# A change to a kernel

A Trainium2 kernel in Tile. Each change is traced through the code before it is run; then its result is given, and at the end why.

## The reference

~~~python
import numpy as np
import jax
import jax.numpy as jnp
def _softmax(x, axis=-1):
    return jax.nn.softmax(x, axis=axis)
def _gelu(x):
    return jax.nn.gelu(x, approximate=True)
def _silu(x):
    return jax.nn.silu(x)
def _sigmoid(x):
    return jax.nn.sigmoid(x)
def _layernorm(x, axis=-1, eps=1e-05):
    m = jnp.mean(x, axis=axis, keepdims=True)
    v = jnp.var(x, axis=axis, keepdims=True)
    return (x - m) / jnp.sqrt(v + eps)
def _scatter_add(tgt, idx, src, axis=0):
    return tgt.at[idx].add(src)
def _segment_sum(src, seg, n):
    return jax.ops.segment_sum(src, seg, n)
kernel_name = 'mk_recurrent_d1_jaxref_r4_6749d9'
def setup_inputs(seed: int=0):
    np.random.seed(seed)
    _w = jnp.asarray
    def _L0_attn_setup():
        import jax, jax.numpy as jnp
        import numpy as np
        D_MODEL = 512
        N_HEADS = 16
        HEAD_DIM = D_MODEL // N_HEADS
        SCALE = HEAD_DIM ** (-0.5)
        key = jax.random.key(seed)
        ks = jax.random.split(key, 9)
        B, L, D = (4, 1024, D_MODEL)
        s = 1.0 / np.sqrt(D)
        inp = {'x': jax.random.normal(ks[0], (B, L, D), dtype=jnp.float32)}
        inp['Wq'] = jax.random.normal(ks[1], (D, D), dtype=jnp.float32) * s
        inp['bq'] = jnp.zeros((D,), dtype=jnp.float32)
        inp['Wk'] = jax.random.normal(ks[2], (D, D), dtype=jnp.float32) * s
        inp['bk'] = jnp.zeros((D,), dtype=jnp.float32)
        inp['Wv'] = jax.random.normal(ks[3], (D, D), dtype=jnp.float32) * s
        inp['bv'] = jnp.zeros((D,), dtype=jnp.float32)
        inp['Wo'] = jax.random.normal(ks[4], (D, D), dtype=jnp.float32) * s
        inp['bo'] = jnp.zeros((D,), dtype=jnp.float32)
        return inp
    _L0_attn_in = _L0_attn_setup()
    def _L0_ffn_setup():
        import jax, jax.numpy as jnp
        import numpy as np
        HIDDEN = 512
        INTER = 2048
        SCALE = 64.0
        def fwht(x):
            orig_shape = x.shape
            n = orig_shape[-1]
            x = x.reshape(-1, n)
            h = 1
            while h < n:
                x = x.reshape(-1, n // (2 * h), 2, h)
                a, b = (x[:, :, 0, :], x[:, :, 1, :])
                x = jnp.stack([a + b, a - b], axis=2).reshape(-1, n)
                h *= 2
            return (x / jnp.sqrt(jnp.asarray(n, x.dtype))).reshape(orig_shape)
        key = jax.random.key(seed)
        ks = jax.random.split(key, 8)
        inp = jax.random.normal(ks[0], (4, 512, HIDDEN), dtype=jnp.float32)
        SU_ug = jnp.where(jax.random.bernoulli(ks[1], 0.5, (HIDDEN,)), 1.0, -1.0).astype(jnp.float32)
        SU_dp = jnp.where(jax.random.bernoulli(ks[2], 0.5, (INTER,)), 1.0, -1.0).astype(jnp.float32)
        Wscale_ug = jax.random.uniform(ks[3], (2 * INTER,), jnp.float32, 0.5, 1.5)
        Wscale_dp = jax.random.uniform(ks[4], (HIDDEN,), jnp.float32, 0.5, 1.5)
        W_up = jax.random.normal(ks[5], (INTER, HIDDEN), dtype=jnp.float32) * 0.02
        W_gate = jax.random.normal(ks[6], (INTER, HIDDEN), dtype=jnp.float32) * 0.02
        W_down = jax.random.normal(ks[7], (HIDDEN, INTER), dtype=jnp.float32) * 0.02
        return {'input': inp, 'SU_ug': SU_ug, 'SU_dp': SU_dp, 'Wscale_ug': Wscale_ug, 'Wscale_dp': Wscale_dp, 'W_up': W_up, 'W_gate': W_gate, 'W_down': W_down}
    _L0_ffn_in = _L0_ffn_setup()
    _d = {'L0_attn_x': _L0_attn_in['x'], 'L0_attn_Wq': _L0_attn_in['Wq'], 'L0_attn_bq': _L0_attn_in['bq'], 'L0_attn_Wk': _L0_attn_in['Wk'], 'L0_attn_bk': _L0_attn_in['bk'], 'L0_attn_Wv': _L0_attn_in['Wv'], 'L0_attn_bv': _L0_attn_in['bv'], 'L0_attn_Wo': _L0_attn_in['Wo'], 'L0_attn_bo': _L0_attn_in['bo'], 'L0_ffn_SU_ug': _L0_ffn_in['SU_ug'], 'L0_ffn_SU_dp': _L0_ffn_in['SU_dp'], 'L0_ffn_Wscale_ug': _L0_ffn_in['Wscale_ug'], 'L0_ffn_Wscale_dp': _L0_ffn_in['Wscale_dp'], 'L0_ffn_W_up': _L0_ffn_in['W_up'], 'L0_ffn_W_gate': _L0_ffn_in['W_gate'], 'L0_ffn_W_down': _L0_ffn_in['W_down']}
    _x0 = _d['L0_attn_x']
    _d['L0_attn_x'] = jax.random.normal(jax.random.fold_in(jax.random.key(seed), 1), (8, 512, 512), dtype=_x0.dtype)
    del _x0
    return _d
def reference(L0_attn_x, L0_attn_Wq, L0_attn_bq, L0_attn_Wk, L0_attn_bk, L0_attn_Wv, L0_attn_bv, L0_attn_Wo, L0_attn_bo, L0_ffn_SU_ug, L0_ffn_SU_dp, L0_ffn_Wscale_ug, L0_ffn_Wscale_dp, L0_ffn_W_up, L0_ffn_W_gate, L0_ffn_W_down):
    def _L0_attn_ref(x, Wq, bq, Wk, bk, Wv, bv, Wo, bo):
        import jax, jax.numpy as jnp
        import numpy as np
        D_MODEL = 512
        N_HEADS = 16
        HEAD_DIM = D_MODEL // N_HEADS
        SCALE = HEAD_DIM ** (-0.5)
        B, L, D = x.shape
        H, Hd = (N_HEADS, HEAD_DIM)
        q = jnp.einsum('bld,ed->ble', x, Wq) + bq
        k = jnp.einsum('bld,ed->ble', x, Wk) + bk
        v = jnp.einsum('bld,ed->ble', x, Wv) + bv
        phi_q = jax.nn.elu(q) + 1.0
        phi_k = jax.nn.elu(k) + 1.0
        phi_q = phi_q.reshape(B, L, H, Hd)
        phi_k = phi_k.reshape(B, L, H, Hd)
        v = v.reshape(B, L, H, Hd)
        kv_sum = jnp.cumsum(phi_k * v, axis=1)
        context = (phi_q * kv_sum).reshape(B, L, D) * SCALE
        return jnp.einsum('bld,ed->ble', context, Wo) + bo
    def _L0_ffn_ref(input, SU_ug, SU_dp, Wscale_ug, Wscale_dp, W_up, W_gate, W_down):
        import jax, jax.numpy as jnp
        import numpy as np
        HIDDEN = 512
        INTER = 2048
        SCALE = 64.0
        def fwht(x):
            orig_shape = x.shape
            n = orig_shape[-1]
            x = x.reshape(-1, n)
            h = 1
            while h < n:
                x = x.reshape(-1, n // (2 * h), 2, h)
                a, b = (x[:, :, 0, :], x[:, :, 1, :])
                x = jnp.stack([a + b, a - b], axis=2).reshape(-1, n)
                h *= 2
            return (x / jnp.sqrt(jnp.asarray(n, x.dtype))).reshape(orig_shape)
        n = SU_ug.shape[0]
        x = input.reshape(-1, n)
        x = fwht(x * SU_ug) / SCALE
        x_up = x @ W_up.T * (Wscale_ug[:INTER] * SCALE)
        x_gate = x @ W_gate.T * (Wscale_ug[INTER:] * SCALE)
        x = jax.nn.silu(x_gate) * x_up
        x = fwht(x * SU_dp) / SCALE
        x = x @ W_down.T * (Wscale_dp * SCALE)
        return x.reshape(input.shape)
    x = L0_attn_x
    xn = _layernorm(x, axis=-1)
    s = _L0_attn_ref(xn, L0_attn_Wq, L0_attn_bq, L0_attn_Wk, L0_attn_bk, L0_attn_Wv, L0_attn_bv, L0_attn_Wo, L0_attn_bo)
    g = _silu(_L0_ffn_ref(xn, L0_ffn_SU_ug, L0_ffn_SU_dp, L0_ffn_Wscale_ug, L0_ffn_Wscale_dp, L0_ffn_W_up, L0_ffn_W_gate, L0_ffn_W_down))
    x = x + s * g
    return x
_drawn_inputs = setup_inputs
def setup_inputs(seed=0):
    import zlib
    import numpy as np
    out = dict(_drawn_inputs(seed))
    spreads = {'L0_attn_bq': (0.0, 0.305),
     'L0_attn_bk': (0.0, 0.281),
     'L0_attn_bv': (0.0, 0.1),
     'L0_attn_bo': (0.0, 0.8)}
    factors = {}
    for name, (base, spread) in spreads.items():
        noise = np.random.default_rng([zlib.crc32(name.encode()), seed]).standard_normal(out[name].shape)
        drawn = base * np.exp(spread * noise) if base else spread * noise
        out[name] = jnp.asarray(drawn.astype(out[name].dtype))
    for name, factor in factors.items():
        out[name] = (out[name] * factor).astype(out[name].dtype)
    return out
~~~

## The kernel

This version passes the check below. Parts that the changes do not touch are left out, as marked.

~~~python
from contextlib import ExitStack, contextmanager
import concourse.bass as bass
import concourse.tile as tile
from concourse import mybir
from concourse.masks import make_identity
from concourse._compat import with_exitstack
F32 = mybir.dt.float32
AF = mybir.ActivationFunctionType
ALU = mybir.AluOpType
PSUM = bass.MemoryType.PSUM
DRAM = bass.MemoryType.DRAM
P1, P2, P7, P3, P4, P5, P6 = range(7)
# ... lines 13 to 28 left out
):
    nc = tc.nc
    P = 128
    B, L, D = x.shape
    FF = wup_t.shape[1]
    KD = D // P
    NT = L // P
    NF = FF // P
    NG = NF // 2
    NU = NG // 2
    H = L // 2
    EPS = 1e-5
    QSCALE = 32 ** -0.5
    const = ctx.enter_context(tc.tile_pool(name="const", bufs=1))
    xop = ctx.enter_context(tc.tile_pool(name="xop", bufs=1))
    hop = ctx.enter_context(tc.tile_pool(name="hop", bufs=2))
    wpool = ctx.enter_context(tc.tile_pool(name="wpool", bufs=4))
    xin = ctx.enter_context(tc.tile_pool(name="xin", bufs=1))
    t8 = ctx.enter_context(tc.tile_pool(name="t8", bufs=6))
    snap = ctx.enter_context(tc.tile_pool(name="snap", bufs=6))
    small = ctx.enter_context(tc.tile_pool(name="small", bufs=2))
    ps = ctx.enter_context(tc.tile_pool(name="ps", bufs=2, space=PSUM))
    dram = ctx.enter_context(tc.tile_pool(name="dram", bufs=1, space=DRAM))
    @contextmanager
    def background(behind=150):
        at = tc.cur_priority
        tc.cur_priority = at + behind
        yield
        tc.cur_priority = at
    cols_sb = const.tile([P, cols.shape[1]], F32, tag="cols", name="cols_sb")
    offs = {}
    at = 0
    for name, n in (
        ("bq", KD), ("bk", KD), ("bv", KD), ("su_ug", KD),
        ("su_dp", NF), ("w_up", NF), ("w_gate", NF),
    ):
        offs[name] = at
# ... lines 66 to 73 stand in the diff
    su_ug = const.tile([P, KD], F32, tag="su_ug", name="su_ug")
    su_dp = const.tile([P, NF], F32, tag="su_dp", name="su_dp")
    def load_x(b, t=None, parts=1):
        if t is None:
            t = xin.tile([P, 3, 7, P], F32, tag="x", name=f"x_{b}")
            t = t.rearrange("p c s e -> p (c s e)")[:, : NT * D].rearrange("p (n d) -> p n d", n=NT)
        n = NT // parts
        for i in range(0, NT, n):
# ... lines 82 to 85 left out
    def layernorm(b, xt, parts=1):
        n = NT // parts
        for i in range(0, NT, n):
            mv = small.tile([P, n, 2], F32, tag="mv", name=f"mv_{b}_{i}")
            for t in range(n):
                st = small.tile([P, 6], F32, tag="st", name=f"st_{b}_{i}_{t}")
# ... lines 92 to 102 left out
    def transposed(b, xt, xo):
        s = b % 2
        for t in range(NT):
            pt = ps.tile([P, KD, P], F32, tag="t", name=f"pt_{b}_{t}")
# ... lines 107 to 110 left out
            if s == 0:
                nc.scalar.copy(o[:, P1 : P2 + 1], pt.rearrange("p (h j) t -> p h j t", h=2))
            else:
                b12, b22 = pt[:, 0:2], pt[:, 2:4]
                nc.scalar.copy(o[:, P3], b22)
                nc.vector.tensor_tensor(o[:, P5], b12, o[:, P1], ALU.subtract)
                nc.vector.tensor_tensor(o[:, P6], b22, o[:, P5], ALU.subtract)
                nc.vector.tensor_tensor(o[:, P7], o[:, P3], b12, ALU.subtract)
        if s == 1:
            o = xo[:, :, 0:4]
            nc.vector.tensor_tensor(o[:, P4], o[:, P2], o[:, P6], ALU.subtract)
    def inner_tokens(xo):
        nc.vector.tensor_tensor(xo[:, :, P5], xo[:, :, P7], xo[:, :, P1], ALU.subtract)
        nc.vector.tensor_tensor(xo[:, :, P6], xo[:, :, P3], xo[:, :, P5], ALU.subtract)
        nc.vector.tensor_tensor(xo[:, :, P4], xo[:, :, P2], xo[:, :, P6], ALU.subtract)
    def inner_t3(xo, factors):
        for i in factors:
            nc.vector.tensor_tensor(xo[:, i, P7], xo[:, i, P3], xo[:, i, P7], ALU.subtract)
    def encode_tokens(eng, o):
        eng.tensor_tensor(o[..., P5, :], o[..., P7, :], o[..., P1, :], ALU.subtract)
        eng.tensor_tensor(o[..., P6, :], o[..., P3, :], o[..., P5, :], ALU.subtract)
# ... lines 132 to 141 stand in the diff
        return wpool.tile([P, 2, 7, P], F32, tag="w", name=f"w_{name}")
    def keep_w(name, w):
        d = dram.tile([P, 2 * 7 * P], F32, tag=f"d_{name}", name=f"d_{name}")
        nc.sync.dma_start(d, w.rearrange("p j s e -> p (j s e)"))
# ... lines 146 to 157 stand in the diff
        for a in range(2):
            tiles = src[:, c0 + a * dc : c0 + a * dc + P].rearrange("(n p) e -> p n e", p=P)
            for b in range(2):
                n = n0 + b * dn
# ... lines 162 to 167 stand in the diff
        d = inner[u][:, :, ("gate", "up").index(m)]
        def store(c, t):
            nc.sync.dma_start(d[:, :, c, :], t)
        store(P1, w0[:, 0])
        store(P2, w0[:, 1])
        store(P4, w1[:, 1])
        t = xin.tile([P, 3, 7, P], F32, tag="x", name=f"s_{m}_{u}")
        nc.vector.tensor_tensor(t[:, 0], w1[:, 0], w1[:, 1], ALU.add)
        store(P5, t[:, 0])
        nc.vector.tensor_tensor(t[:, 1], t[:, 0], w0[:, 0], ALU.subtract)
        store(P6, t[:, 1])
        nc.vector.tensor_tensor(t[:, 2], w0[:, 1], t[:, 1], ALU.subtract)
        store(P3, t[:, 2])
        def s3():
            with background():
                nc.vector.tensor_tensor(t[:, 0], w0[:, 0], w1[:, 0], ALU.subtract)
                store(P7, t[:, 0])
        at(7, s3)
    agenda = []
    now = [0, 0]
    def at(place, fn):
        agenda.append((now[0] + place, now[1], fn))
        now[1] += 1
    def advance(n):
        now[0] += n
        while agenda and min(agenda)[0] < now[0]:
            step = min(agenda, key=lambda e: e[:2])
            agenda.remove(step)
            step[2]()
    def drain():
# ... lines 198 to 208 stand in the diff
                    start=(first and k == 0), stop=(k == n - 1), skip_group_check=True,
                )
        def snapshot(what, i):
# ... lines 212 to 274 stand in the diff
        sums = {}
        def product(p, i, first):
            for lane in range(2):
                nc.tensor.matmul(
                    p[:, lane], w[:, lane, i, :], x[:, i, :],
                    start=(first and lane == 0), stop=True, skip_group_check=True,
                )
        def read(what, m, q):
            s = snap.tile([P, 2, H], F32, tag="s", name=f"{what}_{name}")
            if add is None:
                nc.scalar.copy(s, px)
            else:
                nc.vector.tensor_tensor(s, px, add[:, m, :, q], ALU.add)
            return s
        def p1():
            product(px, P1, True)
            sums["a"] = read("sa", 0, 0)
        def p2():
            product(py, P2, True)
            nc.vector.tensor_tensor(out[:, 0, :, 0], sums["a"], py, ALU.add)
        def p7():
            product(pz, P7, True)
        def p6():
            product(px, P6, False)
            sums["b"] = read("sb", 1, 0)
        def p5():
            product(px, P5, False)
            sums["c"] = read("sc", 1, 1)
            nc.vector.tensor_tensor(out[:, 1, :, 1], sums["c"], pz, ALU.add)
        def p3():
            product(px, P3, False)
            if add is None:
                nc.scalar.copy(out[:, 0, :, 1], px)
            else:
                nc.vector.tensor_tensor(out[:, 0, :, 1], px, add[:, 0, :, 1], ALU.add)
        def p4():
            product(pz, P4, False)
            nc.vector.tensor_tensor(out[:, 1, :, 0], sums["b"], pz, ALU.add)
            if done:
                done()
        for place, fn in ((0, p1), (2, p2), (3, p7), (4, p6), (8, p5), (12, p3), (13, p4)):
# ... lines 316 to 319 left out
    def attention(p, xo, get_w):
        co = hop.tile([P, 2, 7, L], F32, tag="h", name=f"co_{p}")
        def project(m, g, then):
# ... lines 323 to 325 left out
            def whole(px):
                nc.scalar.activation(r[:, 0, 1], px, AF.Identity, bias=b[0])
                then(r)
# ... lines 329 to 338 left out
        def heads(g):
# ... lines 340 to 343 left out
            def with_v(v):
                k = phi["k"]
                for h in range(2):
                    nc.gpsimd.tensor_tensor(v[:, h], v[:, h], k[:, h], ALU.mult)
                    for s in range(2):
                        nc.vector.tensor_tensor_scan(
                            k[:, h, s], ones.to_broadcast([P, L]), v[:, h, s], 0.0, ALU.mult, ALU.add
                        )
            def with_q(q):
                k = phi["k"]
                elu_plus_one(q, f"q_{p}_{g}")
                for h in range(2):
                    nc.vector.scalar_tensor_tensor(
                        co[:, g, h : h + 3 : 2, :], k[:, h], QSCALE, q[:, h], ALU.mult, ALU.mult
                    )
                encode_tokens(nc.gpsimd, co[:, g])
            project("k", g, with_k)
            project("v", g, with_v)
            project("q", g, with_q)
        for g in range(2):
# ... lines 364 to 390 stand in the diff
        def with_gate(px):
            nc.scalar.activation(g[:, 0, 0], g[:, 0, 0], AF.Silu, scale=col("w_gate", f))
            nc.scalar.activation(g[:, 0, 1], px, AF.Silu, scale=col("w_gate", f))
            nc.scalar.activation(g[:, 1], g[:, 1], AF.Silu, scale=col("w_gate", f + NG))
        group(
            f"gate_{p}_{f}", [w[:, 0], w[:, 1]], x_rhs(xo),
            (g[:, 0, 0], g[:, 1, 0], g[:, 1, 1]), with_gate,
        )
        return g
    def up(p, f, g, xo, ho, get_w):
        w = get_w("up", f)
        r = t8.tile([P, 2, 2, L], F32, tag="t", name=f"u_{p}_{f}")
        def with_up(px):
            nc.gpsimd.tensor_tensor(ho[:, P1], g[:, 0, 0], r[:, 0, 0], ALU.mult)
            nc.vector.tensor_tensor(ho[:, P7], g[:, 0, 1], px, ALU.mult)
            nc.gpsimd.tensor_tensor(ho[:, P2 : P3 + 1 : 2], g[:, 1], r[:, 1], ALU.mult)
            encode_tokens(nc.gpsimd, ho)
        group(
            f"up_{p}_{f}", [w[:, 0], w[:, 1]], x_rhs(xo),
            (r[:, 0, 0], r[:, 1, 0], r[:, 1, 1]), with_up,
        )
    def hidden_unit(p, u, xo, ho, get_w, last):
        def new(name):
            return t8.tile([P, 2, 2, 2, H], F32, tag="t", name=f"{name}_{p}_{u}")
        def outer(i, out, add=None, done=None):
            w = get_w("gu", (u, i))
            block_product(f"gu_{p}_{u}_{i}", w, xo[:, i], out, add, done)
        def whole(t, lane):
            return t[:, :, lane].rearrange("p m q t -> p m (q t)")
        def sub(eng, c, a, b):
            eng.tensor_tensor(ho[:, :, c], ho[:, :, a], ho[:, :, b], ALU.subtract)
        def gated(t, a, s, eng):
            g = whole(t, 0)
            for m in range(2):
                nc.scalar.activation(g[:, m], g[:, m], AF.Silu, scale=col("w_gate", u + m * NU + a * NG))
            eng.tensor_tensor(ho[:, :, (P1, P7, P2, P3)[2 * a + s]], g, whole(t, 1), ALU.mult)
        eng = nc.vector if last else nc.gpsimd
        ra, rv, ru1 = new("a"), new("v"), new("u1")
        rest = {}
        def with_u1():
            rest["u3"] = r = new("u3")
            for m in range(2):
                nc.gpsimd.tensor_tensor(r[:, m], ru1[:, m], rv[:, m], ALU.add)
        def with_r():
            for m in range(2):
                nc.gpsimd.tensor_tensor(rv[:, m], rv[:, m], rr[:, m], ALU.add)
            gated(rv, 1, 1, nc.gpsimd)
        def with_c12():
            gated(rest["u3"], 0, 1, eng)
            sub(eng, P5, P7, P1)
            sub(eng, P6, P3, P5)
            sub(eng, P7, P3, P7)
        def with_c21():
            gated(ru1, 1, 0, eng)
            sub(eng, P4, P2, P6)
        outer(P1, ra)
        outer(P5, rv)
        outer(P6, ru1, ra, with_u1)
        outer(P2, ra, ra, lambda: gated(ra, 0, 0, nc.gpsimd))
        rr = new("r")
        outer(P7, rr, ru1, with_r)
        while "u3" not in rest:
# ... lines 453 to 501 stand in the diff
        eng.tensor_tensor(d[:, :, 0], s[:, :, 0], s[:, :, 1], ALU.add)
        eng.tensor_tensor(d[:, :, 1], s[:, :, 0], s[:, :, 1], ALU.subtract)
    def folded_w(name, src, f):
        w = raw_w(f"{name}_{f}", src, 0, 2, 1, f * P, NG * P)
        places = (slice(P1, P7 + 1, 2), slice(P2, P4 + 1, 3))
        rs = []
        def butterflies():
            t = t8.tile([P, 2, 2, 2, 2, P], F32, tag="t", name=f"r_{name}_{f}")
            r2, r = t[:, 0], t[:, 1]
            rs.append(r)
            a, b = (w[:, :, place, :] for place in places)
            nc.vector.tensor_tensor(r2[:, 0], a, b, ALU.add)
            nc.vector.tensor_tensor(r2[:, 1], a, b, ALU.subtract)
            nc.vector.tensor_tensor(r[:, :, 0], r2[:, :, 0], r2[:, :, 1], ALU.add)
            nc.vector.tensor_tensor(r[:, :, 1], r2[:, :, 0], r2[:, :, 1], ALU.subtract)
        def fold():
            for b in range(2):
                p = ps.tile([P, 2, 2, P], F32, tag="t", name=f"pw_{name}_{f}_{b}")
                tc.keep_in_program_order(
                    nc.tensor.matmul(
                        p.rearrange("p j a e -> p (j a e)"), had,
                        rs[0][:, b].rearrange("p j a e -> p (j a e)"), start=True, stop=True,
                    )
                )
                for j in range(2):
                    nc.scalar.activation(
                        w[:, j, places[b], :], p[:, j], AF.Copy, scale=su_ug[:, 2 * b + j : 2 * b + j + 1]
                    )
            encode_weights(nc.vector, w)
            folded[name, f] = w
            if f >= NU:
                with background():
                    inner_w(name, f - NU, folded[name, f - NU], w)
        return w, [(10, butterflies), (5, fold)]
    folded = {}
    wd_f = dram.tile([FF, D], F32, tag="wd_f", name="wd_f")
# ... lines 538 to 543 stand in the diff
        butterfly(nc.vector, r, r2, 1)
        return r
    def fold_down(o, r):
        for a in range(NF // 4):
            p = ps.tile([P, 4, P], F32, tag="t", name=f"pwd_{o}_{a}")
            tc.keep_in_program_order(
                nc.tensor.matmul(
                    p.rearrange("p c e -> p (c e)"), had,
                    r[:, 4 * a : 4 * a + 4].rearrange("p c e -> p (c e)"), start=True, stop=True,
                )
            )
            for c in range(4):
                nc.scalar.activation(
# ... lines 557 to 583 stand in the diff
        for u in range(NU):
            if p == 0:
                queue += [(p, m, f) for m in ("gate", "up") for f in (u, u + NU)]
# ... lines 587 to 602 stand in the diff
        key, w, steps = ahead.pop(0)
        assert key == (m, g), (key, m, g)
# ... lines 605 to 611 stand in the diff
                at(last[key] - now[0], step)
        return w
    xs = [
        load_x(b, hop.tile([P, 2, 7, D], F32, tag="h", name=f"x_{b}")[:, 0, :NT], parts=2)
# ... lines 616 to 625 stand in the diff
        s = src.rearrange("p (a t h) -> p a t h", t=2, h=1 << i)
        d = dst.rearrange("p (a t h) -> p a t h", t=2, h=1 << i)
        nc.gpsimd.tensor_tensor(d[:, :, 0, :], s[:, :, 0, :], s[:, :, 1, :], ALU.add)
        nc.gpsimd.tensor_tensor(d[:, :, 1, :], s[:, :, 0, :], s[:, :, 1, :], ALU.subtract)
        src = dst
    xo = xop.tile([P, 7, 7, H], F32, tag="xo", name="xo_0")
    for b in range(2):
        layernorm(b, xs[b], parts=2)
# ... lines 634 to 652 stand in the diff
                inner_tokens(xo)
        co = attention(p, xo, get_w)
        if p:
            inner_t3(xo, (P1, P5, P6, P2, P7))
            at(9, lambda: inner_t3(xo, (P3, P4)))
        more = p + 1 < B // 2
        hos = []
        def next_x():
            xs = [load_x(2 * p + 2), load_x(2 * p + 3)]
            for s in range(2):
                layernorm(2 * p + 2 + s, xs[s])
            return xs
# ... lines 665 to 673 stand in the diff
            else:
                ho = hop.tile([P, 2, 7, L], F32, tag="h", name=f"ho_{p}_{u}")
                hidden_unit(p, u, xo, ho, get_w, u % 2 == 1)
                if u == 0:
                    project_out(p, co, get_w)
            hos.append(ho)
# ... lines 680 to 699 stand in the diff
    import concourse.bacc as bacc
    from concourse.bass_utils import run_bass_kernel_spmd
    a = {k[3:]: np.asarray(v) for k, v in inputs.items()}
    def columns(v):
        return v.reshape(-1, 128).T
    laid = {
        "x": a["attn_x"],
        "wq_t": a["attn_Wq"].T,
        "wk_t": a["attn_Wk"].T,
        "wv_t": a["attn_Wv"].T,
        "wo_t": a["attn_Wo"].T,
# ... lines 711 to 727 left out
    for name, v in laid.items():
        v = np.ascontiguousarray(v)
        arrays[f"in_{name}_dram"] = v
        args.append(
            nc.dram_tensor(f"in_{name}_dram", v.shape, mybir.dt.from_np(v.dtype), kind="ExternalInput").ap()
        )
    args.append(nc.dram_tensor("out_0_dram", _OUT, F32, kind="ExternalOutput").ap())
# ... lines 735 to 738 left out
~~~

## The check

Each version is built for the chip and then run in the instruction-level simulator with its race detector on. The run must end, and the outputs must be finite and agree with the reference within bounds. A version can fail by a data race, a semaphore race, a deadlock, NaN or inf, wrong values, a read of memory that it has not written, or a refusal by the build. The simulator fills memory that was never written with NaN and refuses most reads of bytes that still belong to an earlier tile. Tile gives a tile its slot at its first write; tiles of one tag take their slots in the order in which the code first writes them, while other ready work may be reordered; a deadlock over slots is found when the kernel is built.

## Change 1, to the kernel above

~~~diff
--- before.py
+++ after.py
@@ -66,8 +66,8 @@
         at += n
     def col(name, i, n=1):
         return cols_sb[:, offs[name] + i : offs[name] + i + n]
-    bo_c = const.tile([P, KD], F32, tag="bo_c", name="bo_c")
-    wsc_c = const.tile([P, KD], F32, tag="wsc_c", name="wsc_c")
+    bo_r = const.tile([P, D], F32, tag="bo_r", name="bo_r")
+    wsc_r = const.tile([P, P], F32, tag="wsc_r", name="wsc_r")
     ident = const.tile([P, P], F32, tag="ident", name="ident")
     had = const.tile([P, P], F32, tag="had", name="had")
     ones = const.tile([P, 1], F32, tag="ones", name="ones")
@@ -132,10 +132,11 @@
         eng.tensor_tensor(o[..., P4, :], o[..., P2, :], o[..., P6, :], ALU.subtract)
         eng.tensor_tensor(o[..., P7, :], o[..., P3, :], o[..., P7, :], ALU.subtract)
     def encode_weights(eng, w):
-        eng.tensor_tensor(w[:, :, P5, :], w[:, :, P7, :], w[:, :, P4, :], ALU.add)
-        eng.tensor_tensor(w[:, :, P6, :], w[:, :, P5, :], w[:, :, P1, :], ALU.subtract)
-        eng.tensor_tensor(w[:, :, P3, :], w[:, :, P2, :], w[:, :, P6, :], ALU.subtract)
-        eng.tensor_tensor(w[:, :, P7, :], w[:, :, P1, :], w[:, :, P7, :], ALU.subtract)
+        w = w.rearrange("p j s e -> p s j e") if len(w.shape) == 4 else w
+        eng.tensor_tensor(w[:, P5], w[:, P7], w[:, P4], ALU.add)
+        eng.tensor_tensor(w[:, P6], w[:, P5], w[:, P1], ALU.subtract)
+        eng.tensor_tensor(w[:, P3], w[:, P2], w[:, P6], ALU.subtract)
+        eng.tensor_tensor(w[:, P7], w[:, P1], w[:, P7], ALU.subtract)
     kept = {}
     inner = {}
     def new_w(name):
@@ -146,12 +147,18 @@
         kept[name] = d
         return w
     def stream_w(name):
-        w = new_w(name)
-        if isinstance(name, tuple):
-            u, i = name
+        w = new_w("%s_%s" % (name[0], name[1] if type(name[1]) is int else "%d_%d" % name[1]))
+        if name[0] == "gu":
+            u, i = name[1]
             nc.sync.dma_start(w, inner[u][:, i])
+        elif name[0] == "down":
+            h, i = name[1]
+            w = by_factor(w, 4)
+            nc.sync.dma_start(w, wd[h][:, i])
         else:
-            nc.sync.dma_start(w.rearrange("p j s e -> p (j s e)"), kept[name])
+            nc.sync.dma_start(flat(w), kept["%s_%d" % name])
+            if name[0] == "o":
+                w = by_factor(w)
         return w
     def raw_w(name, src, n0, dn, step, c0, dc):
         w = new_w(name)
@@ -162,6 +169,28 @@
                 place = (P1, P2, P7, P4)[2 * a + b]
                 nc.sync.dma_start(w[:, :, place, :], tiles[:, n : n + step + 1 : step])
         return w
+    def flat(w):
+        return w.rearrange("p j s e -> p (j s e)")
+    def by_factor(w, n=1):
+        w = flat(w) if len(w.shape) == 4 else w
+        w = w[:, : 7 * n * 2 * P] if n == 1 else w[:, : n * 2 * P]
+        return w.rearrange("p (s e) -> p s e", e=2 * P)
+    def rows_w(w, src, n0, dn):
+        for a in range(2):
+            for b in range(2):
+                n = n0 + b * dn
+                nc.sync.dma_start(
+                    w[:, (P1, P2, P7, P4)[2 * a + b]], src[n * P : (n + 1) * P, a * 2 * P : (a + 1) * 2 * P]
+                )
+    wd = [dram.tile([P, 7, 4, 2 * P], F32, tag=f"d_down_{h}", name=f"d_down_{h}") for h in range(2)]
+    def down_w(u, j):
+        t = t8.tile([P, 2, 7, P], F32, tag="t", name=f"wd_{u}_{j}")
+        w = by_factor(t)
+        rows_w(w, wd_f, u + NU * j, NG)
+        def encode():
+            encode_weights(nc.vector, w)
+            nc.sync.dma_start(wd[u // 2][:, :, 2 * (u % 2) + j], w)
+        at(8, encode)
     def inner_w(m, u, w0, w1):
         if u not in inner:
             inner[u] = dram.tile([P, 7, 2, 7, P], F32, tag=f"d_gu_{u}", name=f"d_gu_{u}")
@@ -198,11 +227,11 @@
         advance(max([0] + [e[0] + 1 - now[0] for e in agenda]))
     def bank(tag, name, n):
         return ps.tile([P, n, L // n], F32, tag=tag, bufs={"px": 3, "py": 1, "pz": 2}[tag], name=f"{tag}_{name}")
-    def group(name, ws, rhs, dst, then, bias=(None, None), early=None, at_x=None, add=False, done=None):
+    def group(name, ws, rhs, dst, then, bias=(None, None)):
         n = len(ws)
         u = n
-        def product(p, i, first, ks=None):
-            for k in ks or range(n):
+        def product(p, i, first):
+            for k in range(n):
                 r = rhs(k, i)
                 nc.tensor.matmul(
                     p.rearrange("p a t -> p (a t)") if len(r.shape) == 2 else p, ws[k][:, i, :], r,
@@ -212,63 +241,117 @@
             s = snap.tile([P, L], F32, tag="s", name=f"{what}_{name}")
             b = bias[min(i, 1)]
             p = px.rearrange("p a t -> p (a t)")
-            if add:
-                nc.vector.tensor_tensor(s, p, dst[i], ALU.add)
-            elif b is None:
+            if b is None:
                 nc.scalar.copy(s, p)
             else:
                 nc.scalar.activation(s, p, AF.Identity, bias=b)
             return s
         def output(i, s, p):
             nc.vector.tensor_tensor(dst[i], s, p.rearrange("p a t -> p (a t)"), ALU.add)
-            if done:
-                done(i)
         px, py, pz = (bank(t, name, 2) for t in ("px", "py", "pz"))
         sums = {}
-        def p1(ks=None):
-            product(px, P1, True, ks)
-            if ks is None or n - 1 in ks:
-                sums["a"] = snapshot("sa", 0)
+        def p1():
+            product(px, P1, True)
+            sums["a"] = snapshot("sa", 0)
         def p2():
             product(py, P2, True)
             output(0, sums["a"], py)
         def p6():
             product(px, P6, False)
             sums["b"] = snapshot("sb", 1)
-        def p7(ks=None):
-            product(pz, P7, True, ks)
+        def p7():
+            product(pz, P7, True)
         def p5():
             product(px, P5, False)
             sums["c"] = snapshot("sc", 2)
             output(2, sums["c"], pz)
         def p3():
             product(px, P3, False)
-            if at_x:
-                at_x(px.rearrange("p a t -> p (a t)"))
         def p4():
             product(pz, P4, False)
             output(1, sums["b"], pz)
-            if then:
-                then(px.rearrange("p a t -> p (a t)"))
-        if early:
-            a, b = range(early), range(early, n)
-            at(0, lambda: p1(a))
-            at(u, lambda: p7(a))
-            late = max([u] + [e[0] - now[0] for e in agenda])
-            at(late, lambda: p1(b))
-            at(late, lambda: p7(b))
-            at(late, p6)
-            at(late + u, p2)
-            at(late + 2 * u, p5)
-        else:
-            at(0, p1)
-            at(u, p2)
-            at(3 * u, p6)
-            at(5 * u, p7)
-            at(6 * u, p5)
+            then(px.rearrange("p a t -> p (a t)"))
+        at(0, p1)
+        at(u, p2)
+        at(3 * u, p6)
+        at(5 * u, p7)
+        at(6 * u, p5)
         at(9 * u, p3)
         at(11 * u, p4)
         advance(7 * u)
+        between()
+    def token_groups(name, n, tok, wts, dst, add=None, early=None, done=None):
+        px, py, pz = {}, {}, {}
+        sums, ws = {}, {}
+        def product(p, i, g, first, ks=None):
+            if i not in ws:
+                ws[i] = wts(i)
+            for k in ks or range(n):
+                t = tok(k, i)
+                for c in range(2):
+                    nc.tensor.matmul(
+                        p[:, c], t[:, (2 * g + c) * P : (2 * g + c + 1) * P], ws[i](k),
+                        start=(first and k == 0 and c == 0), stop=(k == n - 1), skip_group_check=True,
+                    )
+        def read(what, o, a, s, g):
+            if o is None:
+                o = snap.tile([P, 2, 2 * P], F32, tag="s", name=f"{what}_{name}_{g}")
+            if add is None:
+                nc.scalar.copy(o, px[g])
+            else:
+                nc.vector.tensor_tensor(o, px[g], add(a, s, g), ALU.add)
+            return o
+        def output(o, p, a, s, g):
+            nc.vector.tensor_tensor(dst(a, s, g), o, p, ALU.add)
+            if done:
+                done(a, s, g)
+        def p1(g, ks=None):
+            if g not in px:
+                px[g] = bank("px", f"{name}_{g}", 2)
+            product(px[g], P1, g, True, ks)
+            if ks is None or n - 1 in ks:
+                sums["a", g] = read("sa", None, 0, 0, g)
+        def p7(g, ks=None):
+            if g not in pz:
+                pz[g] = bank("pz", f"{name}_{g}", 2)
+            product(pz[g], P7, g, True, ks)
+        def p2(g):
+            py[g] = bank("py", f"{name}_{g}", 2)
+            product(py[g], P2, g, True)
+            output(sums["a", g], py[g], 0, 0, g)
+        def p6(g):
+            product(px[g], P6, g, False)
+            sums["b", g] = read("sb", None, 1, 0, g)
+        def p5(g):
+            product(px[g], P5, g, False)
+            s = read("sc", None, 1, 1, g)
+            output(s, pz[g], 1, 1, g)
+        def p3(g):
+            product(px[g], P3, g, False)
+            read("", dst(0, 1, g), 0, 1, g)
+            if done:
+                done(0, 1, g)
+        def p4(g):
+            product(pz[g], P4, g, False)
+            output(sums["b", g], pz[g], 1, 0, g)
+        steps = [(p, g) for p in (p1, p7) for g in range(2)]
+        place = 0
+        if early:
+            a, b = range(early), range(early, n)
+            for p, g in steps:
+                at(place, lambda p=p, g=g: p(g, a))
+                place += early
+            place = max([place] + [e[0] - now[0] for e in agenda])
+            for p, g in steps:
+                at(place, lambda p=p, g=g: p(g, b))
+                place += n - early
+            steps = []
+        steps += [(p2, 0), (p6, 0), (p2, 1), (p6, 1)]
+        steps += [(p, g) for p in (p5, p3, p4) for g in range(2)]
+        for p, g in steps:
+            at(place, lambda p=p, g=g: p(g))
+            place += n
+        advance(place)
         between()
     def block_product(name, w, x, out, add, done):
         px, py, pz = (bank(t, name, 2) for t in ("px", "py", "pz"))
@@ -364,27 +447,26 @@
             heads(g)
         return co
     def put_by(name, t):
-        d = dram.tile([P, 4 * L], F32, tag=f"d_{name}", name=f"d_{name}")
-        nc.sync.dma_start(d, t.rearrange("p o s t -> p (o s t)"))
+        d = dram.tile([P, NT * D], F32, tag=f"d_{name}", name=f"d_{name}")
+        nc.sync.dma_start(d, t.rearrange("p n d -> p (n d)"))
         kept[name] = d
     def fetch(name):
-        t = t8.tile([P, 2, 2, L], F32, tag="t", name=name)
-        nc.sync.dma_start(t.rearrange("p o s t -> p (o s t)"), kept[name])
+        t = t8.tile([P, NT, D], F32, tag="t", name=name)
+        nc.sync.dma_start(t.rearrange("p n d -> p (n d)"), kept[name])
         return t
+    def block(t, a, g):
+        return t[:, 2 * g : 2 * g + 2, a * 2 * P : (a + 1) * 2 * P]
     def project_out(p, co, get_w):
-        def out_tiles(g):
-            w = get_w("o", g)
-            b = (bo_c[:, g : g + 1], bo_c[:, g + 2 : g + 3])
-            r = t8.tile([P, 2, 2, L], F32, tag="t", name=f"o_{p}_{g}")
-            def whole(px):
-                nc.scalar.activation(r[:, 0, 1], px, AF.Identity, bias=b[0])
-                put_by(f"s_{p}_{g}", r)
-            group(
-                f"o_{p}_{g}", [w[:, 0], w[:, 1]], lambda k, i: co[:, k, i, :],
-                (r[:, 0, 0], r[:, 1, 0], r[:, 1, 1]), whole, b,
-            )
-        for g in range(2):
-            out_tiles(g)
+        ws = [get_w("o", k) for k in range(2)]
+        r = [t8.tile([P, NT, D], F32, tag="t", name=f"o_{p}_{s}") for s in range(2)]
+        def bias(a, s, g):
+            return bo_r[:, a * 2 * P : (a + 1) * 2 * P].unsqueeze(1).to_broadcast([P, 2, 2 * P])
+        token_groups(
+            f"o_{p}", 2, lambda k, i: co[:, k, i, :], lambda i: lambda k: ws[k][:, i],
+            lambda a, s, g: block(r[s], a, g), bias,
+        )
+        for s in range(2):
+            put_by(f"s_{p}_{s}", r[s])
     def gate(p, f, xo, get_w):
         w = get_w("gate", f)
         g = t8.tile([P, 2, 2, L], F32, tag="t", name=f"g_{p}_{f}")
@@ -453,49 +535,38 @@
             advance(1)
         outer(P3, rest["u3"], rest["u3"], with_c12)
         outer(P4, ru1, rr, with_c21)
-    def down(p, half, hos, get_w, ds, ss):
-        def out_tiles(g):
-            ws = [get_w("down", (g, 2 * half + k)) for k in range(2)]
-            wl = [ws[k // 2][:, k % 2] for k in range(4)]
-            places = ((0, 0), (1, 0), (1, 1))
-            eng = (nc.gpsimd, nc.vector)[g]
-            if half:
-                d, r = ds[g], ss[g]
-            else:
-                d = t8.tile([P, 2, 2, L], F32, tag="t", name=f"dn_{p}_{g}")
-            def gated(o, s):
-                nc.scalar.activation(
-                    d[:, o, s], d[:, o, s], AF.Silu, scale=wsc_c[:, g + 2 * o : g + 2 * o + 1]
+    def down(p, half, hos, get_w, ds=None, ss=None, ys=None):
+        if half == 0:
+            ds = [t8.tile([P, NT, D], F32, tag="t", name=f"dn_{p}_{s}") for s in range(2)]
+        parts = {}
+        def gated(a, s, g):
+            d, r, y = (block(t[s], a, g) for t in (ds, ss, ys))
+            nc.scalar.activation(d, d, AF.Silu)
+            last = p == B // 2 - 1 and (a, s) == (1, 0)
+            (nc.vector if last else nc.gpsimd).tensor_tensor(r, r, d, ALU.mult)
+            nc.vector.tensor_tensor(y, y, r, ALU.add)
+            parts[s, g] = parts.get((s, g), 0) + 1
+            if parts[s, g] == 2:
+                nc.sync.dma_start(
+                    out[2 * p + s, 2 * g * P : (2 * g + 2) * P].rearrange("(n p) d -> p n d", p=P),
+                    ys[s][:, 2 * g : 2 * g + 2],
                 )
-                eng.tensor_tensor(r[:, o, s], r[:, o, s], d[:, o, s], ALU.mult)
-            def at_x(px):
-                if half == 0:
-                    nc.scalar.copy(d[:, 0, 1], px)
-                else:
-                    nc.vector.tensor_tensor(d[:, 0, 1], d[:, 0, 1], px, ALU.add)
-                    gated(0, 1)
-            group(
-                f"dn_{p}_{half}_{g}", wl, lambda k, i: hos[k // 2][:, k % 2, i, :],
-                [d[:, o, s] for o, s in places],
-                None if half else (lambda px: put_by(f"d_{p}_{g}", d)),
-                early=(None if g else 3 if p == 0 else 2), at_x=at_x, add=(half == 1),
-                done=(lambda i: gated(*places[i])) if half else None,
-            )
-        for g in range(2):
-            out_tiles(g)
+        def wts(i):
+            w = get_w("down", (half, i))
+            return lambda k: w[:, k]
+        def at_ds(a, s, g):
+            return block(ds[s], a, g)
+        token_groups(
+            f"dn_{p}_{half}", 4, lambda k, i: hos[k // 2][:, k % 2, i, :], wts, at_ds,
+            at_ds if half else None, 3 if p == 0 else 2, gated if half else None,
+        )
+        if half == 0:
+            for s in range(2):
+                put_by(f"d_{p}_{s}", ds[s])
     def load_y(p, s):
         y = t8.tile([P, NT, D], F32, tag="t", name=f"y_{p}_{s}")
         nc.sync.dma_start(y, x[2 * p + s].rearrange("(n p) d -> p n d", p=P))
         return y
-    def finish(p, ss, ys):
-        for s in (1, 0):
-            for t in range(NT):
-                y = ys[s][:, t]
-                pt = ps.tile([P, KD, P], F32, tag="t", name=f"po_{p}_{s}_{t}")
-                for o in range(KD):
-                    nc.tensor.transpose(pt[:, o, :], ss[o % 2][:, o // 2, s, t * P : (t + 1) * P], ident)
-                nc.vector.tensor_tensor(y, y, pt.rearrange("p o t -> p (o t)"), ALU.add)
-                nc.sync.dma_start(out[2 * p + s, t * P : (t + 1) * P, :], y)
     def butterfly(eng, dst, src, h):
         s = src.rearrange("p (a t h) e -> p a t (h e)", t=2, h=h)
         d = dst.rearrange("p (a t h) e -> p a t (h e)", t=2, h=h)
@@ -538,6 +609,8 @@
     def butterflies_down(o, rs):
         r, r2 = rs[:, o % 2], rs[:, 2]
         nc.sync.dma_start(r, wdown_t[:, o * P : (o + 1) * P].rearrange("(c p) e -> p c e", p=P))
+        nc.sync.dma_start(wsc_r, wscale_dp[o * P : (o + 1) * P].partition_broadcast(P))
+        nc.vector.tensor_tensor(r, r, wsc_r.unsqueeze(1).to_broadcast([P, NF, P]), ALU.mult)
         butterfly(nc.vector, r2, r, 8)
         butterfly(nc.vector, r, r2, 4)
         butterfly(nc.vector, r2, r, 2)
@@ -557,27 +630,25 @@
                     r[:, 4 * a + c], p[:, c], AF.Copy, scale=su_dp[:, 4 * a + c : 4 * a + c + 1]
                 )
         nc.sync.dma_start(wd_f[:, o * P : (o + 1) * P].rearrange("(c p) e -> p c e", p=P), r)
-    sources = {"q": wq_t, "k": wk_t, "v": wv_t, "o": wo_t}
+    sources = {"q": wq_t, "k": wk_t, "v": wv_t}
     def first_w(m, g):
         if m == "gate":
             return folded_w(m, wgate_t, g)
         if m == "up":
             return folded_w(m, wup_t, g)
-        if m == "down":
-            og, u = g
-            name, eng = f"down_{og}_{u}", nc.vector
-            w = raw_w(name, wd_f, u, NG, NU, og * P, 2 * P)
+        name, eng = f"{m}_{g}", nc.gpsimd
+        if m == "o":
+            t = new_w(name)
+            w = by_factor(t)
+            rows_w(w, wo_t, g, 2)
         else:
-            name, eng = f"{m}_{g}", nc.gpsimd
-            w = raw_w(name, sources[m], 0, 2, 1, g * P, 2 * P)
+            t = w = raw_w(name, sources[m], 0, 2, 1, g * P, 2 * P)
         def encode():
             encode_weights(eng, w)
-            keep_w(name, w)
+            keep_w(name, t)
         return w, [(5, encode)]
     def later_w(m, g):
-        if m == "gu":
-            return stream_w(g), []
-        return stream_w(f"down_{g[0]}_{g[1]}" if m == "down" else f"{m}_{g}"), []
+        return stream_w((m, g)), []
     queue = []
     for p in range(B // 2):
         queue += [(p, m, g) for g in range(2) for m in ("k", "v", "q")]
@@ -587,16 +658,16 @@
             else:
                 queue += [(p, "gu", (u, i)) for i in (P1, P5, P6, P2, P7, P3, P4)]
             if u == 0:
-                at_o = len(queue) - (3 if p == 0 else 0)
+                at_o = len(queue) - (2 if p == 0 else 0)
                 queue[at_o:at_o] = [(p, "o", 0), (p, "o", 1)]
             if u % 2:
-                queue += [(p, "down", (g, u - 1 + k)) for g in range(2) for k in range(2)]
+                queue += [(p, "down", (u // 2, i)) for i in (P1, P7, P2, P6, P5, P3, P4)]
     ahead = []
     last = {}
     def ask(n):
         while queue and len(ahead) < n:
             p, m, g = queue.pop(0)
-            w, steps = (first_w if p == 0 else later_w)(m, g)
+            w, steps = (first_w if p == 0 and m != "down" else later_w)(m, g)
             ahead.append(((m, g), w, steps))
     def get_w(m, g):
         ask(3)
@@ -605,7 +676,7 @@
         while steps:
             steps.pop(0)[1]()
         for i, (key, _, steps) in enumerate(ahead):
-            left = 1 + (i > 0 and key[0] != "down")
+            left = 1 + (i > 0 and key[0] != "o")
             while steps and len(steps) >= left:
                 place, step = steps.pop(0)
                 last[key] = max(now[0] + place, last.get(key, 0) + 4)
@@ -616,10 +687,9 @@
         for b in range(2)
     ]
     nc.scalar.dma_start(cols_sb, cols)
-    nc.scalar.dma_start(bo_c, bo.rearrange("(c p) -> p c", p=P))
-    nc.scalar.dma_start(wsc_c, wscale_dp.rearrange("(c p) -> p c", p=P))
+    nc.scalar.dma_start(bo_r, bo.partition_broadcast(P))
     make_identity(nc, ident)
-    had2 = const.tile([P, P], F32, tag="had2", name="had2")
+    had2 = t8.tile([P, P], F32, tag="t", name="had2")
     src = ident
     for i in range(7):
         dst = had if i % 2 == 0 else had2
@@ -634,19 +704,23 @@
         transposed(b, xs[b], xo)
     nc.vector.memset(ones, 1.0)
     nc.vector.tensor_scalar(su_ug, col("su_ug", 0, KD), D ** -0.5, None, ALU.mult)
-    nc.vector.tensor_tensor(su_dp, col("su_dp", 0, NF), col("w_up", 0, NF), ALU.mult)
-    nc.vector.tensor_scalar(wsc_c, wsc_c, FF ** -0.5, None, ALU.mult)
+    nc.vector.scalar_tensor_tensor(
+        su_dp, col("su_dp", 0, NF), FF ** -0.5, col("w_up", 0, NF), ALU.mult, ALU.mult
+    )
     rs = hop.tile([P, 3, NF, P], F32, tag="h", name="rd")
     rd = {}
     groups = [0]
+    plan = {}
+    for o, (a, b) in enumerate(((0, 2), (5, 7), (7, 9), (9, 11))):
+        plan.setdefault(a, []).append(lambda o=o: rd.update({o: butterflies_down(o, rs)}))
+        plan.setdefault(b, []).insert(0, lambda o=o: fold_down(o, rd[o]))
+    for n, u, j in ((11, 0, 0), (11, 0, 1), (12, 1, 0), (12, 1, 1), (16, 2, 0), (17, 2, 1), (18, 3, 0), (19, 3, 1)):
+        plan.setdefault(n, []).append(lambda u=u, j=j: down_w(u, j))
     def between():
-        n = groups[0]
+        for step in plan.pop(groups[0], []):
+            with background():
+                step()
         groups[0] += 1
-        if n % 3 == 2 and n // 3 < 4:
-            fold_down(n // 3, rd[n // 3])
-        if n % 3 == 0 and n // 3 < 4:
-            with background():
-                rd[n // 3] = butterflies_down(n // 3, rs)
     for p in range(B // 2):
         if p:
             with background():
@@ -665,9 +739,9 @@
         for u in range(NU):
             if p == 0:
                 gs = [gate(p, u, xo, get_w)]
+                gs.append(gate(p, u + NU, xo, get_w))
                 if u == 0:
                     project_out(p, co, get_w)
-                gs.append(gate(p, u + NU, xo, get_w))
                 ho = hop.tile([P, 2, 7, L], F32, tag="h", name=f"ho_{p}_{u}")
                 for m in range(2):
                     up(p, u + m * NU, gs[m], xo, ho[:, m], get_w)
@@ -680,20 +754,19 @@
             if more and u == (2 if p else 3):
                 xs = next_x()
             if u == 1:
-                down(p, 0, hos, get_w, None, None)
+                down(p, 0, hos, get_w)
                 hos = []
         if more:
             xo = xop.tile([P, 7, 7, H], F32, tag="xo", name=f"xo_{p + 1}")
             for s in range(2):
                 transposed(2 * p + 2 + s, xs[s], xo)
         ds, ss = [], []
-        for g in range(2):
-            ds.append(fetch(f"d_{p}_{g}"))
-            ss.append(fetch(f"s_{p}_{g}"))
-        ys = {s: load_y(p, s) for s in (1, 0)}
-        down(p, 1, hos, get_w, ds, ss)
+        for s in range(2):
+            ds.append(fetch(f"d_{p}_{s}"))
+            ss.append(fetch(f"s_{p}_{s}"))
+        ys = [load_y(p, s) for s in range(2)]
+        down(p, 1, hos, get_w, ds, ss, ys)
         drain()
-        finish(p, ss, ys)
 _OUT = (8, 512, 512)
 def kernel(**inputs):
     import numpy as np
~~~

### Trace

1. The diff, hunk by hunk.
   - Const: `bo_c`, `wsc_c` become `bo_r` [P,512] and `wsc_r` [P,128].
   - `encode_weights` takes a permuted view, or a [P,7,256] view.
   - `stream_w` takes (m,g) and reads `wd[h][:, i]` for down.
   - New: `flat`, `by_factor`, `rows_w`, the DRAM pair `wd` [P,7,4,256], and `down_w` with `at(8, encode)`.
   - `group` loses early, add, done and at_x. `token_groups` is new, on px (3 bufs), py (1), pz (2) and the snap tag "s".
   - `put_by`, `fetch`, `project_out` and `down` use the [P,NT,D] layout. `finish` goes.
   - `butterflies_down` scales by `wsc_r`.
   - `first_w`, `later_w`, the queue order and the `left` rule in `get_w` change.
   - `had2` moves to t8, FF ** -0.5 moves into `su_dp`, and `plan` drives `between`. Gate u+NU now comes before `project_out`, and `ys` is a list.

2. SBUF space, in bytes per partition. hop 2 x 28672 = 57344; xop 50176; wpool 4 x 7168 = 28672; xin 10752; t8 6 x 8192 = 49152; snap 6 x 2048 = 12288. The sum is 208384. Const holds cols 64 x 4 = 256, bo_r 2048, wsc_r 512, ident 512, had 512, su_dp 64, and su_ug and ones at 32 each: 3968. The total is 212352 against about 212,800 (about 208 KiB), so about 450 remain for `small`, whose printed tags take 2 x (32+32) = 128. Its other tags are in lines left out. The printed sums fit, and had2 in t8 saves 512.

3. View shapes. `by_factor(w)` takes 1792 elements as 7 x 256. `by_factor(w, 4)` takes 1024 as 4 x 256, which matches `wd[h][:, i]`. `down_w` writes `wd[u // 2][:, :, 2 * (u % 2) + j]`, a [P,7,256] view, from a tile of the same shape. Row tiles are u+4j and u+4j+8, the same as the removed `raw_w(name, wd_f, u, NG, NU, ...)`. These agree.

4. Do the seven products still combine correctly? In `token_groups`, (0,0) = P1+P2, (1,1) = P1+P6+P5+P7, (0,1) = P1+P6+P5+P3 and (1,0) = P1+P6+P7+P4. The old `group` gave the same four. The `add` places match each output. Algebra closed.

5. PSUM flags. A bank [P,2,256] fp32 is 2 KiB. `start=(first and k == 0 and c == 0)` clears it once. The c=1 column block then finds clear bits and overwrites, which is what the Trainium skill's PSUM page gives for disjoint columns. With `early`, the second part starts at k=3 or k=2 and never sets start. Closed.

6. Could pz run out of slots? After gate(0,4) with u=2, its p4 is due 8 places later, while p7 of g=1 is emitted at place 6 and is a third pz tile against two slots. The older p4 needs its own pz and snapshot "b", both already present, and no new slot, so it is ready work that may go ahead of the waiting write. The printed lines show no cycle.

7. When is `wd[0]` complete? Groups are counted by `between`. Attention makes six (k, v, q for two g), indices 0 to 5. Then gate0=6, gate4=7, o=8, up0=9, up4=10, gate1=11, gate5=12, up1=13, up5=14. `plan` runs `fold_down(3)` and then `down_w(0, 0)`, `down_w(0, 1)` after group 11; their encodes at +8 fall inside group 12, whose advance is 14. `down_w(1, 0)` and `down_w(1, 1)` run after group 12, with `at(8, encode)`.

8. When is `wd[0]` first read? The queue around here is gate1, gate5, up1, up5, then down P1, P7, ... `get_w("gate", 1)` holds gate1, gate5, up1. `get_w("gate", 5)` holds gate5, up1, up5. `get_w("up", 1)` calls `ask(3)`, which holds up1, up5 and down P1, and so runs `later_w`, `stream_w` and `nc.sync.dma_start(w, wd[h][:, i])` with h=0, i=P1. That call is made right after the `between` of group 12, before any `advance`. The encodes for u=1 are still on the agenda, 8 places away.

9. Result of that order: the DMA reads all four k of `wd[0][:, P1]`. k=0,1 are written. k=2,3 are written only by `nc.sync.dma_start(wd[u // 2][:, :, 2 * (u % 2) + j], w)` for u=1, emitted later in the code. Does a tracked dependency repair it? No: dependencies follow traced order, so the later store becomes a write after the read. `background` alters only `tc.cur_priority`. The read takes DRAM bytes that no instruction has written.

10. A second place: `get_w` inside `token_groups`. `ws[i] = wts(i)` is called from agenda callbacks, and `advance` does `now[0] += n` before it runs them, so `now` is already the end T of the whole down group. At the P3 request, ahead is P3, P4, gate2; gate2's butterflies go to T+10. At the P4 request its fold goes to max(T+5, T+14) = T+14. Both leave `steps`.

11. Next comes `gate(0, 2)` at now = T. `while steps: steps.pop(0)[1]()` finds an empty list and nothing flushes the agenda. `group` puts p1 at T, p2 at T+2, p6 at T+6, p7 at T+10 and p5 at T+12. So p6 reads `w[:, k, P6]` before `encode_weights` at T+14 ever writes it. `raw_w` wrote only P1, P2, P7 and P4. This wpool slot belonged to earlier tiles, so the read is of bytes this tile does not own. P1 and P2 would be unfolded as well.

12. Remaining places, briefly. `wsc_r` is loaded before its multiply and reused with tracked order. `su_dp` takes FF ** -0.5 once, and wscale_dp multiplies the columns once. The down request order P1, P7, P2, P6, P5, P3, P4 matches the queue. For half 1, wd[1] stages run after groups 16 to 19, before the prefetch near up3. p=1 weights have no steps.

13. Weighing: both faults follow from traced code order, on every schedule. The earliest is the prefetch of `wd[0][:, P1]` with k=2,3 unwritten; the gate2 weights with P6 unwritten come next. Both are reads of memory never written, so the forecast is a failure of that kind, before any output is compared.

Verdict before the run: it reads memory that it has not written, or goes out of bounds (chance of passing: 4 in 100).

### Result

The version produced NaN or inf.

~~~text
NonfiniteError: d_down_0_92 has 65536 nan elements, 50%
~~~

## Trying a fix

Step 9 found it: 65536 is 128 x 2 x 256, k=2,3 of one 131072-element `d_down_0` read, hence 50%. The u=1 stages must finish before `get_w("up", 1)`; plan 11 suffices. Step 11's slip needs `now` at callback time.

~~~diff
--- before.py
+++ after.py
@@ -219,9 +219,11 @@
         now[1] += 1
     def advance(n):
-        now[0] += n
-        while agenda and min(agenda)[0] < now[0]:
+        end = now[0] + n
+        while agenda and min(agenda)[0] < end:
             step = min(agenda, key=lambda e: e[:2])
             agenda.remove(step)
+            now[0] = max(now[0], step[0])
             step[2]()
+        now[0] = end
     def drain():
         advance(max([0] + [e[0] + 1 - now[0] for e in agenda]))
@@ -715,5 +717,5 @@
         plan.setdefault(a, []).append(lambda o=o: rd.update({o: butterflies_down(o, rs)}))
         plan.setdefault(b, []).insert(0, lambda o=o: fold_down(o, rd[o]))
-    for n, u, j in ((11, 0, 0), (11, 0, 1), (12, 1, 0), (12, 1, 1), (16, 2, 0), (17, 2, 1), (18, 3, 0), (19, 3, 1)):
+    for n, u, j in ((11, 0, 0), (11, 0, 1), (11, 1, 0), (11, 1, 1), (16, 2, 0), (17, 2, 1), (18, 3, 0), (19, 3, 1)):
         plan.setdefault(n, []).append(lambda u=u, j=j: down_w(u, j))
     def between():
~~~

All four encodes now fall 8 places into gate5's 14, before the P1 prefetch. Gate2's butterflies fall 6 places, its fold 2, before the down group ends. Four `down_w` tiles now queue at once in the six t8 slots, but each frees itself by its own encode and store. `s3` also moves earlier. A slot deadlock or a fault hidden by the NaN remains possible; passing is likelier. Chance of passing: 77 in 100.

The patched version passed the check.

The run confirms the two hunks together; neither ran alone, so step 11's slip is recounted, not shown, and no chip ran the patched version. The patch cures the fault. It gives up the spread of the `u=1` stages into a later group. With the prefetch where it stands, the `u=1` stores have to be traced before `get_w("up", 1)`; moving the prefetch later would be another cure. `get_w` still trusts places and never flushes a step left on the agenda.

## Why change 1 failed

The deciding rule comes from the code's order: a read takes its data from stores traced before it, and a store traced later only waits for that read. The NaN comes from the simulator's fill of unwritten memory. Before the change no `wd` copy stood between `wd_f` and the first use of the down weights: `raw_w` read `wd_f` itself, after the last fold. A chip would be harmed too, since half of the P1 weights would be whatever the DRAM held.

The trace in hindsight. The cause was right; the outcome class was not. Steps 7, 8 and 9 decided it and hold. Step 13 is false in "Both are reads of memory never written, so the forecast is a failure of that kind": the first is such a read, but the check reported it by its NaN, and the second, by step 11 itself, reads a slot that earlier tiles had used. Steps 10 and 11 name a second fault that no run showed alone; recounted, butterflies at T+10 and fold at T+14 do come after p6 at T+6. Before the change, the `get_w` calls of `down` stood outside agenda callbacks, where `now` was current. In the patched version `advance` moves `now` event by event. Change 1 had already been built and run as far as the NaN, and a deadlock over slots is found at the build, so the slot doubt of step 6 is closed. Step 2 rested partly on left-out `small` tags.

To carry over. When a change stages weights through DRAM with delayed stores and also prefetches them, list the traced position of every slice's store against the earliest prefetch, not against the first use.
